# A change to a kernel

A Trainium2 kernel in raw Bass. Each change is traced through the code before it is run; then its result is given, and at the end why.

## The inputs

From the reference program:

~~~python
kernel_name = 'mk_macaron_d1_jaxref_r4_6a38c8'
~~~

The reference program's inputs, by name, type and shape:

~~~text
L0_attn_resid: float32 [2, 1024, 1024]
L0_attn_Wq: float32 [1024, 1024]
L0_attn_Wk: float32 [1024, 256]
L0_attn_Wv: float32 [1024, 256]
L0_attn_Wo: float32 [1024, 1024]
L0_ffn_gate_w: float32 [8, 1024]
L0_ffn_base_w: float32 [1024, 1024]
L0_ffn_base_b: float32 [1024]
L0_ffn_lora_A: float32 [8, 16, 1024]
L0_ffn_lora_B: float32 [8, 1024, 16]
~~~

## The kernel

This version passes the check below. Parts that the changes do not touch are left out, as marked.

~~~python
from contextlib import ExitStack
import numpy as np
import concourse.bass as bass
from concourse import mybir
F32 = mybir.dt.float32
F32R = mybir.dt.float32r
BF16 = mybir.dt.bfloat16
U32 = mybir.dt.uint32
ALU = mybir.AluOpType
ACT = mybir.ActivationFunctionType
P = 128
B, T, D = 2, 1024, 1024
N = B * T
KC = D // P
NT = N // P
HALF = 512
NH, NKV, DH = 32, 8, 32
G = NH // NKV
# ... lines 19 to 24 stand in the diff
def split_products(pe, out, stat_hi, stat_lo, mov_hi, mov_lo, start, stop):
    pe.matmul(out, stat_hi, mov_hi, start=start, stop=False)
    pe.matmul(out, stat_hi, mov_lo, start=False, stop=False)
    return pe.matmul(out, stat_lo, mov_hi, start=False, stop=stop)
def wait_apart(eng, sem, value, passed):
    eng.wait_ge(sem, value)
    eng.sem_inc(passed, 1)
# ... lines 32 to 51 stand in the diff
            wq_hi, wq_lo = prep["wq"]
        if attn:
            wo_hi = sb("wo_hi", [P, KC, D], F32R)
            wo_lo = sb("wo_lo", [P, KC, D], F32R)
            ctxT = sb("ctxT", [P, 2, 2, KC, P], F32R)
        x_ring = sb("x_ring", [P, 4, D], F32)
        half_bias = sb("half_bias", [P, D], F32)
        h = sb("h", [P, D], F32)
        wo_raw = [x_ring[:, 2, :], x_ring[:, 3, :], h[:]]
        hT_hi = sb("hT_hi", [P, 2, KC, P], F32R)
        hT_lo = sb("hT_lo", [P, 2, KC, P], F32R)
# ... lines 63 to 74 left out
        w2 = sb("w2", [P, 1], F32)
        wf1 = sb("wf1", [P, E], F32)
        wf2 = sb("wf2", [P, E], F32)
        w_full = sb("w_full", [P, E, 1], F32)
        low_s = sb("low_s", [P, ER], F32)
        lowT_hi = sb("lowT_hi", [P, P], F32R)
        lowT_lo = sb("lowT_lo", [P, P], F32R)
        ident = sb("ident", [P, P], F32)
# ... lines 83 to 93 stand in the diff
        def raw_count(i):
            return 16 * sum(1 for j in range(i + 1) if j % RAW == i % RAW and items[j][0] != "B")
        x_loaded = [sem(f"x_loaded{s}") for s in range(4)]
        if prep:
            raw_loaded = [sem(f"raw_loaded{s}") for s in range(RAW)]
            b_loaded = sem("b_loaded")
            raw_turned = sem("raw_turned")
            copy_stored = sem("copy_stored")
# ... lines 102 to 115 left out
        w_lo_done = sem("w_lo_done")
# ... lines 117 to 120 left out
        hT_hi_done = sem("hT_hi_done")
        hT_lo_done = sem("hT_lo_done")
        gl_done = sem("gl_done")
        route = sem("route")
        exp_done = sem("exp_done")
        low_ready = sem("low_ready")
        low_turned = sem("low_turned")
        lowT_hi_done = sem("lowT_hi_done")
# ... lines 129 to 134 stand in the diff
        def x_wait(eng, i, u):
            eng.wait_ge(x_loaded[u % 4], (i + u // 4) * 16 + 16)
        def load_x(eng, t, s):
            eng.dma_start(x_ring[:, s, :], x_src[bass.ds(t * P, P), :]).then_inc(x_loaded[s], 16)
        def load_ctx(eng, t, par):
            for part, src in enumerate((attn["ctx_hi"], attn["ctx_lo"])):
                eng.dma_start(ctxT[:, par, part, :, :].bitcast(F32), src[bass.ds(t, 1), :, :, :].rearrange("t c p n -> p (t c) n")).then_inc(ctx_loaded[par], 16)
        def run_tiles(eng, step):
            with eng.Fori(0, NT // 4 - 1, 1) as i:
                for u in range(4):
                    step(i, 4 * i + u, u, 3)
            for u in range(4):
                step(NT // 4 - 1, NT - 4 + u, u, 3 - u)
        def turned_view(n, kind):
            v = turn_ps[n % 2]
            return v[:, :, 0:E] if kind == "gate" else v
        def weight_view(kind, k, part):
# ... lines 152 to 160 stand in the diff
        def wq_piece(part, i, u):
            return flat((wq_hi, wq_lo)[part])[:, bass.ds((4 * i + u) * PIECE, PIECE)]
        block = ctx.enter_context(nc.Block())
        @block.sync
        def _(sp):
            sp.dma_start(ident[:], consts["identity"]).then_inc(const_loaded, 16)
            sp.dma_start(expert[:], consts["expert"]).then_inc(const_loaded, 16)
            if attn:
                load_ctx(sp, 0, 0)
                for k in range(KC):
                    if k >= len(wo_raw):
                        sp.wait_ge(w_lo_done, k - len(wo_raw) + 1)
# ... lines 173 to 175 left out
            for i, (kind, k) in enumerate(items):
                s = i % RAW
                if i == EARLY:
# ... lines 179 to 181 left out
                if kind == "B":
                    with nc.allow_non_contiguous_dma("64-byte runs of lora_B"):
                        for e in range(E):
                            dst = raw[:, s, :].rearrange("p (c e r) -> p c e r", e=E, r=R)[:, :, e, :]
                            ins = sp.dma_start(dst, prep["lora_B"][e].rearrange("(c p) r -> p c r", p=P))
                            ins.then_inc(b_loaded, 16)
                elif kind == "gate":
                    sp.dma_start(raw[0:E, s, :], prep["gate_w"]).then_inc(raw_loaded[s], 16)
                elif kind == "A":
                    sp.dma_start(raw[:, s, :], prep["lora_A"].rearrange("e r d -> (e r) d")).then_inc(raw_loaded[s], 16)
                else:
                    sp.dma_start(raw[:, s, :], prep["base_w"][k * P:(k + 1) * P, :]).then_inc(raw_loaded[s], 16)
            if attn:
                load_x(sp, 1, 1)
            sp.dma_start(half_bias[:], base_b.rearrange("(a n) -> a n", a=1).broadcast_to([P, D])).then_inc(bias_loaded, 16)
            if attn:
                sp.wait_ge(w_lo_done, KC)
# ... lines 199 to 207 stand in the diff
                    load_ctx(sp, t + 2, u % 2)
                if more >= 3:
                    s = (u + 3) % 4
# ... lines 211 to 228 stand in the diff
            pool.sem_inc(stored[3], 16)
            pool.wait_ge(bias_loaded, 16)
            pool.tensor_scalar(half_bias[:], half_bias[:], 0.5, None, ALU.mult).then_inc(bias_ready, 1)
            pool.wait_ge(bias_ready, 1)
            with pool.Fori(0, NT // 4, 1) as i:
                for u in range(4):
                    pool.wait_ge(h_ready, 4 * i + u + 1)
                    pool.tensor_tensor(x_ring[:, u, :], x_ring[:, u, :], half_bias[:], ALU.add).then_inc(bias_added, 1)
                    if prep:
                        pool.wait_ge(wq_hi_done, 4 * i + (u + 1))
                        pool.tensor_tensor(wq_piece(1, i, u), wq_raw[:, u % 2, :], wq_piece(0, i, u).bitcast(F32),
# ... lines 240 to 246 stand in the diff
                pe.sem_inc(wo_added, 2)
            if prep:
                pe.sem_inc(wq_lo_done, 2)
            pe.wait_ge(const_loaded, CONSTS)
            def turn_raw(i):
                kind, s = items[i][0], i % RAW
                if kind == "B":
                    pe.wait_ge(b_loaded, 16 * E)
                else:
                    pe.wait_ge(raw_loaded[s], raw_count(i))
                if i >= 2:
                    pe.wait_ge(w_lo_done, i - 1)
                out = turn_ps[i % 2]
                for c in range(KC):
                    if kind == "gate":
                        last = pe.transpose(out[:, c, 0:E], raw[0:E, s, c * P:(c + 1) * P], ident[0:E, 0:E])
                    else:
                        last = pe.transpose(out[:, c, :], raw[:, s, c * P:(c + 1) * P], ident[:])
                last.then_inc(raw_turned, 1)
# ... lines 266 to 296 stand in the diff
                for half in range(2):
                    pe.wait_ge(wo_added, 2 * t + half + 1)
                    cols = slice(half * HALF, (half + 1) * HALF)
                    for c in range(KC):
                        last = split_products(pe, wo_ps[:, half, :], ctxT[:, par, 0, c, :], ctxT[:, par, 1, c, :],
# ... lines 302 to 308 stand in the diff
                        for half in range(2):
                            cols = slice(half * HALF, (half + 1) * HALF)
                            last = split_products(pe, banks[:, half, :], ctxT[:, t, 0, c, :], ctxT[:, t, 1, c, :],
                                                  wo_hi[:, c, cols], wo_lo[:, c, cols], c == 0, c == KC - 1)
                            if c == KC - 1:
                                last.then_inc(wo_done, 1)
# ... lines 315 to 341 stand in the diff
            def high_weight(i):
                kind, k = items[i]
                act.wait_ge(raw_turned, i + 1)
                act.activation(weight_view(kind, k, 0), turned_view(i, kind), ACT.Copy,
                               scale=0.5 if kind == "base" else 1.0).then_inc(w_hi_done, 1)
            def high_hT(t, par):
                act.wait_ge(h_turned, t + 1)
                act.activation(hT_hi[:, par, :, :], hT_ps, ACT.Copy).then_inc(hT_hi_done, 1)
# ... lines 350 to 357 left out
            for i in range(min(EARLY, len(items))):
                high_weight(i)
            deviation(0)
            for i in range(EARLY, min(TURN_H, len(items))):
                high_weight(i)
            high_hT(0, 0)
            deviation(1)
            for i in range(TURN_H, len(items)):
                high_weight(i)
# ... lines 367 to 373 stand in the diff
                act.activation(lowT_hi[:], lowT_ps, ACT.Copy).then_inc(lowT_hi_done, 1)
                if more >= 2:
                    deviation(t + 2)
                if prep:
                    act.wait_ge(wq_loaded[u % 2], (2 * i + u // 2) * 16 + 16)
                    act.activation(wq_piece(0, i, u), wq_raw[:, u % 2, :], ACT.Copy).then_inc(wq_hi_done, 1)
            run_tiles(act, step)
        @block.vector
        def _(dve):
            def low_weight(i):
                kind, k = items[i]
                src = turned_view(i, kind)
                dve.wait_ge(w_hi_done, i + 1)
                if kind == "base":
                    for c in range(0, KC, 4):
                        last = dve.scalar_tensor_tensor(weight_view(kind, k, 1)[:, c:c + 4, :], src[:, c:c + 4, :], 0.5,
                                                 weight_view(kind, k, 0)[:, c:c + 4, :].bitcast(F32), ALU.mult, ALU.subtract)
                    last.then_inc(w_lo_done, 1)
                else:
                    dve.tensor_tensor(weight_view(kind, k, 1), src, weight_view(kind, k, 0).bitcast(F32),
                                      ALU.subtract).then_inc(w_lo_done, 1)
            def layer_norm(i, t, u):
                x = x_ring[:, u % 4, :]
# ... lines 397 to 400 left out
                for half in range(2):
                    dve.bn_stats(stats[:, half, :], x[:, half * HALF:(half + 1) * HALF]).then_inc(ln_step, 1)
                wait_apart(dve, ln_step, 4 * t + 2, passed)
                dve.bn_aggr(mv[:], stats[:, :, :].rearrange("p a b -> p (a b)")).then_inc(ln_step, 1)
                dve.wait_ge(std_ready, t + 1)
                dve.reciprocal(rstd[:], std[:]).then_inc(ln_step, 1)
                dve.wait_ge(ln_step, 4 * t + 4)
                dve.wait_ge(h_turned, t)
                dve.tensor_scalar(h[:], x, mv[:, 0:1], rstd[:, 0:1], ALU.subtract, ALU.mult).then_inc(h_ready, 1)
            def low_hT(t, par):
# ... lines 411 to 418 stand in the diff
                dve.max_index(top_idx[:], top[:], logits).then_inc(route, 1)
                dve.tensor_tensor(gap[:], top[:, 1:2], top[:, 0:1], ALU.subtract).then_inc(route, 1)
                dve.wait_ge(route, ROUTE * t + 3)
                dve.tensor_copy(idx_f[:], top_idx[:, 0:2]).then_inc(route, 1)
                dve.wait_ge(exp_done, t + 1)
                dve.tensor_scalar(onep[:], expgap[:], 1.0, None, ALU.add).then_inc(route, 1)
                dve.wait_ge(route, ROUTE * t + 5)
                dve.reciprocal(w1[:], onep[:]).then_inc(route, 1)
                dve.wait_ge(route, ROUTE * t + 6)
                dve.tensor_tensor(w2[:], expgap[:], w1[:], ALU.mult).then_inc(route, 1)
                dve.tensor_scalar(wf1[:], expert[:], idx_f[:, 0:1], w1[:, 0:1], ALU.is_equal, ALU.mult).then_inc(route, 1)
                dve.wait_ge(route, ROUTE * t + 8)
                dve.tensor_scalar(wf2[:], expert[:], idx_f[:, 1:2], w2[:, 0:1], ALU.is_equal, ALU.mult).then_inc(route, 1)
                dve.wait_ge(route, ROUTE * t + 9)
                dve.tensor_tensor(w_full[:, :, 0], wf1[:], wf2[:], ALU.add).then_inc(route, 1)
# ... lines 434 to 440 stand in the diff
                for half in range(2):
                    cols = slice(half * HALF, (half + 1) * HALF)
                    dve.wait_ge(wo_done, 2 * t + half + 1)
                    dve.tensor_tensor(x_ring[:, u % 4, cols], banks[:, half, :], x_ring[:, u % 4, cols],
                                      ALU.add).then_inc(wo_added, 1)
            dve.wait_ge(const_loaded, CONSTS)
            if attn:
                for k in range(KC):
                    dve.wait_ge(w_hi_done, k + 1)
                    dve.tensor_tensor(wo_lo[:, k, :], wo_raw[k % len(wo_raw)], wo_hi[:, k, :].bitcast(F32),
                                      ALU.subtract).then_inc(w_lo_done, 1)
                dve.wait_ge(w_lo_done, KC)
                add_projection(0, 0, 0)
            for i in range(min(EARLY, len(items))):
                low_weight(i)
            layer_norm(0, 0, 0)
# ... lines 457 to 469 stand in the diff
                dve.tensor_tensor(lowT_lo[:], lowT_ps, lowT_hi[:].bitcast(F32), ALU.subtract).then_inc(lowT_lo_done, 1)
                if more >= 2:
                    if attn:
# ... lines 473 to 482 stand in the diff
    NCH = T // HALF
    TC = HALF // P
    KV = NKV * DH
    WRAW = 4
    NO = KC + KV // P
    with ExitStack() as ctx:
        def sb(n, shape, dt):
            return ctx.enter_context(nc.sbuf_tensor(f"qkv_{n}", shape, dt))
        def sem(n):
            return ctx.enter_context(nc.semaphore(f"qkv_{n}"))
# ... lines 493 to 496 left out
        hT_hi = sb("hT_hi", [P, NCH, KC, HALF], F32R)
        hT_lo = sb("hT_lo", [P, NCH, KC, HALF], F32R)
        x_ring = sb("x_ring", [P, 2, D], F32)
        h = sb("h", [P, D], F32)
# ... lines 501 to 507 left out
        rot = sb("rot", [P, 2, HALF], F32)
        rope = sb("rope", [P, 2, HALF], F32)
        rope_hi = sb("rope_hi", [P, 2, HALF], F32R)
        rope_lo = sb("rope_lo", [P, 2, HALF], F32R)
        v_out = sb("v_out", [P, 2, KV], F32)
        ident = sb("ident", [P, P], F32)
        ps = ctx.enter_context(nc.psum_tensor("qkv_ps", [P, 8, HALF], F32))
        hT_ps = ps[:, 0:2, :].rearrange("p a (c n) -> p (a c) n", n=P)
# ... lines 516 to 528 left out
        hT_lo_done = sem("hT_lo_done")
# ... lines 530 to 549 left out
        def _(sp):
            sp.dma_start(ident[:], consts["identity"]).then_inc(const_loaded, 16)
            def load_x(t, slot):
                sp.wait_ge(h_ready, t + 1)
                sp.dma_start(x_ring[:, slot, :], x_src[bass.ds(t * P, P), :]).then_inc(x_loaded[slot], 16)
# ... lines 555 to 558 left out
            for j in range(KC):
                if j >= WRAW:
                    sp.wait_ge(wkv_lo_done, j - WRAW + 1)
                for cols, src in ((slice(0, KV), w["Wk"]), (slice(KV, 2 * KV), w["Wv"])):
                    sp.dma_start(wkv_raw[:, j % WRAW, cols], src[j * P:(j + 1) * P, :]).then_inc(wkv_loaded[j % WRAW], 16)
            with sp.Fori(TC // 2, NT // 2, 1) as i:
# ... lines 565 to 567 left out
        def _(pe):
            pe.sem_inc(h_ready, 2)
            pe.sem_inc(cos_done, 4)
            pe.sem_inc(rope_done, 2)
            pe.sem_inc(lo_done, 2)
            pe.sem_inc(v_copied, 2)
            for first_free in (hT_lo_done, h_turned, v_done, ln_step):
                pe.sem_inc(first_free, 1)
            for first_free in out_stored + v_stored:
                pe.sem_inc(first_free, 16)
            pe.wait_ge(const_loaded, 16)
            def turn_h(b, t):
                tile = b * (NCH * TC) + t
                pe.wait_ge(h_ready, tile + 3)
                pe.wait_ge(hT_lo_done, tile + 1)
                for c in range(KC):
                    last = pe.transpose(hT_ps[:, c, :], h[:, c * P:(c + 1) * P], ident[:])
                last.then_inc(h_turned, 1)
            for t in range(TC):
                turn_h(0, t)
            def step(b, ch, more):
                pe.wait_ge(hT_lo_done, b * (NCH * TC) + ((ch + 1) * TC + 1))
                for o in range(NO):
# ... lines 591 to 595 left out
                    cols = slice((o % KC) * P, (o % KC + 1) * P)
                    for c in range(KC):
                        last = split_products(pe, ps[:, 2 + g % 4, :], wh[:, c, cols], wl[:, c, cols],
                                              hT_hi[:, ch, c, :], hT_lo[:, ch, c, :], c == 0, c == KC - 1)
                    last.then_inc(proj_done, 1)
                    if more and o % 2 == 1 and o // 2 < TC:
                        turn_h(b, (ch + 1) * TC + o // 2)
                for s in range(TC):
                    t = ch * TC + s
                    pe.wait_ge(v_copied, b * (NCH * TC) + (t + 1))
                    for c in range(KC):
                        tok = slice(s * P, (s + 1) * P)
                        last = split_products(pe, ps[:, 6 + t % 2, 0:KV], hT_hi[:, ch, c, tok], hT_lo[:, ch, c, tok],
                                              wkv_hi[:, c, KV:2 * KV], wkv_lo[:, c, KV:2 * KV], c == 0, c == KC - 1)
                    last.then_inc(v_done, 1)
            run_chunks(pe, step)
        @block.scalar
        def _(act):
# ... lines 614 to 616 left out
            def high_hT(b, t):
                tile = b * (NCH * TC) + t
                act.wait_ge(h_turned, tile + 2)
                act.activation(hT_hi[:, (t // TC) % NCH, :, (t % TC) * P:(t % TC + 1) * P], hT_ps, ACT.Copy).then_inc(hT_hi_done, 1)
# ... lines 621 to 624 left out
            def store_out(b, g):
                ch, o = g // NO, g % NO
                cols = slice(ch * HALF, (ch + 1) * HALF)
                act.wait_ge(hi_done, b * (NCH * NO) + (g + 1))
                act.wait_ge(lo_done, b * (NCH * NO) + (g + 3))
                for part, buf in enumerate((rope_hi, rope_lo)):
                    q_group = scr[("q_hi", "q_lo")[part]][bass.ds(b * NKV + o % KC, 1), ch, :, :]
                    rows = q_group.rearrange("n r t -> (n r) t") if o < KC \
                        else k_rows[part][bass.ds(b * KV + (o - KC) * P, P), cols]
                    act.dma_start(rows, buf[:, g % 2, :].bitcast(F32)).then_inc(out_stored[g % 2], 16)
            def store_v(b, t):
                act.wait_ge(v_copied, b * (NCH * TC) + (t + 3))
                dst = scr["v"][bass.ds(b * NKV, NKV), t * P:(t + 1) * P, :].rearrange("n t d -> t n d")
# ... lines 638 to 647 left out
            def step(b, ch, more):
# ... lines 649 to 659 left out
                for s in range(TC):
# ... lines 661 to 663 left out
                    act.activation(v_out[:, t % 2, :], ps[:, 6 + t % 2, 0:KV], ACT.Copy).then_inc(v_copied, 1)
# ... lines 665 to 674 left out
        def _(pool):
# ... lines 676 to 685 left out
            with pool.Fori(0, B, 1) as b:
                for g in range(NCH * NO):
                    cols = slice((g // NO) * HALF, (g // NO + 1) * HALF)
                    pool.wait_ge(swapped, b * (NCH * NO) + (g + 1))
                    pool.tensor_tensor(rot[:, g % 2, :], rot[:, g % 2, :], sin[:, cols], ALU.mult).then_inc(sin_done, 1)
# ... lines 691 to 695 left out
        def _(dve):
            def moments(b, t):
                dve.wait_ge(x_loaded[t % 2], b * (NCH * TC * 8) + 16 * (t // 2 + 1))
                dve.wait_ge(ln_step, 4 * (b * (NCH * TC) + t) + 1)
                for half in range(2):
                    dve.bn_stats(stats[:, half, :], x_ring[:, t % 2, half * HALF:(half + 1) * HALF]).then_inc(ln_step, 1)
# ... lines 702 to 704 left out
            def normalize(b, t):
# ... lines 706 to 710 left out
                dve.tensor_scalar(h[:], x_ring[:, t % 2, :], mv[:, 0:1], rstd[:, 0:1], ALU.subtract, ALU.mult).then_inc(h_ready, 1)
            def low_hT(b, t):
                at = (slice(None), (t // TC) % NCH, slice(None), slice((t % TC) * P, (t % TC + 1) * P))
                dve.wait_ge(hT_hi_done, b * (NCH * TC) + (t + 1))
                dve.tensor_tensor(hT_lo[at], hT_ps, hT_hi[at].bitcast(F32), ALU.subtract).then_inc(hT_lo_done, 1)
            def rope_sum(b, g):
                dve.wait_ge(sin_done, b * (NCH * NO) + (g + 1))
                dve.wait_ge(cos_done, b * (NCH * NO) + (g + 5))
                dve.tensor_tensor(rope[:, g % 2, :], rope[:, g % 2, :], rot[:, g % 2, :], ALU.add).then_inc(rope_done, 1)
# ... lines 720 to 727 left out
            def step(b, ch, more):
                cols = slice(ch * HALF, (ch + 1) * HALF)
                for o in range(NO):
                    g = ch * NO + o
                    bank = ps[:, 2 + g % 4, :]
# ... lines 733 to 739 left out
                    dve.tensor_tensor(rope[:, g % 2, :], bank, cos[:, cols], ALU.mult).then_inc(cos_done, 1)
# ... lines 741 to 746 left out
def attention_stage(nc, consts, scr, fw, copy):
    NQ = T // P
    QH = NQ // 2
    RING = 3
    SLOTS = 3
    BANKS = 3
    LATE = 1
    LONG = 384
    PROBS = 4
# ... lines 756 to 762 stand in the diff
        def sb(n, shape, dt):
            return ctx.enter_context(nc.sbuf_tensor(f"at_{n}", shape, dt))
        def sem(n):
            return ctx.enter_context(nc.semaphore(f"at_{n}"))
        qs = sb("qs", [KROWS + 2, RING, 2, G, HALF], F32R)
        ks = sb("ks", [KROWS + 2, RING, T], F32R)
        vs = sb("vs", [P, RING, NQ, DH], F32)
        ones = sb("ones", [P, DH], F32)
        probs = sb("probs", [P, PROBS, G, HALF], F32)
# ... lines 772 to 777 left out
        sums = sb("sums", [P, HALF], F32)
        sumT = sb("sumT", [P, HALF // DH, DH], F32)
        recipT = sb("recipT", [P, HALF // DH, 1], F32)
        recip = sb("recip", [P, HALF], F32)
        ctxn = sb("ctxn", [P, 2, HALF], F32)
        ctx_hi = sb("ctx_hi", [P, 2, HALF], F32R)
        ctx_lo = sb("ctx_lo", [P, 2, HALF], F32R)
        ps = ctx.enter_context(nc.psum_tensor("at_ps", [P, 8, HALF], F32))
        slot_ps = [ps[:, b, :] for b in range(SLOTS)]
        score_ps = [ps[:, SLOTS + b, :] for b in range(BANKS)]
        ctx_ps = ps[:, 6, :]
        sum_ps = ps[:, 7, :]
# ... lines 790 to 793 left out
        fw_loaded = sem("fw_loaded")
# ... lines 795 to 814 left out
        def queries(u):
            half, j = units[u]
            return max(half * HALF, j * P), (half + 1) * HALF
# ... lines 818 to 822 left out
        def row_keys(i, c):
            return min(HALF, (i + 1) * P - c * HALF)
# ... lines 825 to 827 left out
        done, at = 0.0, 0
        for it, wgt in zip(first, weight):
            while at < NU - 1 and sum(room[:at + 1]) / sum(room) < (done + wgt / 2) / sum(weight):
                at += 1
            places[at].append(it)
# ... lines 833 to 837 left out
        def place_items(u, more):
# ... lines 839 to 841 left out
            return [(start + x, it) for x, it in enumerate(places[u])]
        def portions(u, items):
            late = LATE if queries(u)[1] - queries(u)[0] >= LONG else 0
            n = max(len(items) - late, 0)
            return [items[n * g // G:n * (g + 1) // G] for g in range(G)] + [items[n:]]
# ... lines 847 to 853 left out
        def first_step_over(n):
            return not isinstance(n, int) or n > 0
        block = ctx.enter_context(nc.Block())
        def steps(eng, step):
            step(0, 0, 0, 2)
            loops = (NG - 2) // RING
            with eng.Fori(0, loops, 1) as i:
                for r in range(RING):
                    step(RING * i + (r + 1), (r + 1) % RING, i + (r + 2) // RING, 2 if NG - 1 - RING * loops >= 2 else 1)
            for n in range(RING * loops + 1, NG):
                step(n, n % RING, (n + 1) // RING, min(NG - 1 - n, 2))
        @block.sync
        def _(sp):
            for dst, k in ((ident, "identity"), (score_mask, "score_mask")):
                sp.dma_start(dst[:], consts[k]).then_inc(const_loaded, 16)
            def load(n, nm):
                one = bass.ds(n, 1)
                for row, part in enumerate((0, 0, 1)):
                    sp.dma_start(qs[row * DH:(row + 1) * DH, nm, :, :, :].rearrange("p h g t -> p (h g) t").bitcast(F32),
                                 q_src[part][one, :, :, :].rearrange("n d g t -> (n d) g t")).then_inc(stacks_loaded[nm], 16)
                for row, part in enumerate(("k_hi", "k_lo", "k_hi")):
                    sp.dma_start(ks[row * DH:(row + 1) * DH, nm, :].bitcast(F32),
                                 scr[part][one, :, :].rearrange("n d t -> (n d) t")).then_inc(stacks_loaded[nm], 16)
                sp.dma_start(vs[:, nm, :, :],
                             scr["v"][one, :, :].rearrange("n (j p) d -> p (n j) d", p=P)).then_inc(stacks_loaded[nm], 16)
            def load_rows(nm, half, q):
                sp.wait_ge(slot_read, q + (SLOTS + 1))
                for row, src in enumerate((neg_hi, neg_lo)):
                    dst = qs[KROWS + row:KROWS + row + 1, nm, half, :, :].rearrange("p g t -> p (g t)")
                    sp.dma_start(dst.bitcast(F32), src[:, half, :].bitcast(F32)).then_inc(rows_loaded[half], 16)
            def store(n, half):
                sp.wait_ge(clo_done, 2 * n + (half + 3))
                b, kv = n // NKV, n % NKV
                for buf, name in ((ctx_hi, "ctx_hi"), (ctx_lo, "ctx_lo")):
                    dst = scr[name][bass.ds(b * NQ + half * QH, QH), bass.ds(kv, 1), :, :].rearrange("t k p n -> p (t k) n")
                    sp.dma_start(dst, buf[:, half, :].bitcast(F32).rearrange("p (t n) -> p t n", n=P)).then_inc(ctx_stored[half], 16)
# ... lines 890 to 898 stand in the diff
                    sp.wait_ge(unit_done, NU * n + PROBS)
                    load(n + 2, (nm + 2) % RING)
                for part in range(2):
                    sp.dma_start(flat(fw["wt"][part])[:, bass.ds(n * PIECE, PIECE)].bitcast(F32),
                                 copy["wt"][part][:, bass.ds(n * PIECE, PIECE)]).then_inc(fw_loaded, 16)
                if more:
                    load_rows((nm + 1) % RING, 0, SEQ * n + (PRE + position(("turn", 0), more)))
                if first_step_over(n):
                    store(n - 1, 1)
                store(n, 0)
            steps(sp, step)
# ... lines 910 to 916 stand in the diff
            pool.sem_inc(clo_done, 2)
            def mask(n, u):
                tile = probs[:, u % PROBS, :, 0:P]
                wait_apart(pool, exp_done, NU * G * n + (G * (u + 1) + BANKS), passed)
                pool.affine_select(out=tile, in_=tile, compare_op=ALU.is_ge, fill=0.0, base=0,
                                   pattern=[[0, G], [1, P]], channel_multiplier=-1).then_inc(mask_done, 1)
            def divide(n, half):
                pool.wait_ge(recip_done, 2 * n + (half + 2))
# ... lines 925 to 946 left out
            divide(NG - 1, 1)
            low(NG - 1, 1)
        @block.tensor
        def _(pe):
            for count, start in ((slot_read, SLOTS), (exp_done, BANKS), (unit_done, PROBS), (sum_copied, 1), (sum_turned, 1), (recipT_done, 1),
                                 (ctx_copied, 1), (recip_done, 1), (mult_done, 1), (rows_loaded[0], 16),
                                 (rows_loaded[1], 16), (ctx_stored[0], 16), (ctx_stored[1], 16)):
                pe.sem_inc(count, start)
            pe.wait_ge(const_ready, 2)
            pe.wait_ge(const_loaded, 32)
            def slot_item(it, nm, q, slot, all_read=False):
# ... lines 958 to 965 left out
                pe.matmul(out[:, 0:keys], qs[0:KROWS, nm, i // QH, g, (i % QH) * P:(i % QH + 1) * P],
                          ks[0:KROWS, nm, c * HALF:c * HALF + keys], start=True, stop=True).then_inc(slot_filled, 1)
            def scores(n, nm, u, g):
# ... lines 969 to 973 left out
                pe.matmul(score_ps[(u * G + g) % BANKS][:, 0:z - a], ks[:, nm, j * P:(j + 1) * P], qs[:, nm, half, g, a - half * HALF:z - half * HALF],
                          start=True, stop=True).then_inc(scores_done, 1)
            def products(n, nm, u, between):
                half, j = units[u]
                a, z = queries(u)
                at = slice(a - half * HALF, z - half * HALF)
# ... lines 980 to 983 left out
                for bank, stat, copied in ((ctx_ps, vs[:, nm, j, :], ctx_copied), (sum_ps, ones[:], sum_copied)):
# ... lines 985 to 988 left out
                    for g in range(G):
                        last = pe.matmul(bank[g * DH:(g + 1) * DH, at], stat, probs[:, u % PROBS, g, 0:z - a],
                                         start=j == 0, stop=u in LAST)
                last.then_inc(unit_done, 1)
            pe.wait_ge(stacks_loaded[0], LOADS)
            for q, it in enumerate(first):
# ... lines 995 to 1014 left out
        def _(act):
# ... lines 1016 to 1057 left out
            high(NG - 1, 1)
        @block.vector
        def _(dve):
            dve.memset(ks[KROWS:KROWS + 2, :, :].bitcast(F32), 1.0).then_inc(const_ready, 1)
            dve.wait_ge(const_loaded, 32)
            def slot_item(it, n, q, slot):
# ... lines 1064 to 1070 left out
                src = slot_ps[slot][:, 0:keys]
                half, tile = i // QH, i % QH
                own = slice(tile, tile + 1)
# ... lines 1074 to 1079 left out
                dve.tensor_tensor_reduce(out=src, in0=src, in1=mask, scale=1.0, scalar=part_max[:, g, own] if c else -3.0e38,
                                         op0=ALU.add, op1=ALU.max, accum_out=out).then_inc(slot_read, 1)
            def reciprocal(n, half):
# ... lines 1083 to 1091 left out
                dve.transpose(recip[:], recipT[:].broadcast_to([P, HALF // DH, DH])).then_inc(recip_done, 1)
            for q, it in enumerate(first):
# ... lines 1094 to 1103 left out
            reciprocal(NG - 1, 1)
def build(nc, ins, consts, out):
    x = ins["L0_attn_resid"].rearrange("b t d -> (b t) d")
    y = out.rearrange("b t d -> (b t) d")
    raw = {k: ins["L0_ffn_" + k] for k in ("gate_w", "base_w", "lora_A", "lora_B")}
    base_b = ins["L0_ffn_base_b"]
    attn_w = {k: ins["L0_attn_" + k] for k in ("Wk", "Wv")}
    x1 = nc.dram_tensor("x1", (N, D), F32).ap()
    scr = {k: nc.dram_tensor(f"scr_{k}", shape, dt).ap() for k, shape, dt in (
        ("q_hi", (NG, T // HALF, G * DH, HALF), F32), ("q_lo", (NG, T // HALF, G * DH, HALF), F32),
# ... lines 1114 to 1120 stand in the diff
            fw = ffn_weights(nc, inner, "f1")
            ffn_stage(nc, "f1", x, x1, fw, base_b, consts, prep={"wq": wq, "Wq": ins["L0_attn_Wq"], "copy": copy, **raw})
        qkv_stage(nc, x1, wq, attn_w, consts, scr)
    with ExitStack() as ctx:
        fw = ffn_weights(nc, ctx, "f2")
        attention_stage(nc, consts, scr, fw, copy)
        ffn_stage(nc, "f2", x1, y, fw, base_b, consts,
                  attn={"wo": ins["L0_attn_Wo"], "ctx_hi": scr["ctx_hi"], "ctx_lo": scr["ctx_lo"]})
def shape_constants():
# ... lines 1130 to 1144 left out
    return {"identity": np.eye(P, dtype=f), "expert": np.tile(np.arange(E, dtype=f), (P, 1)),
            "rope_cos": np.tile(cos, (P // DH, 1)), "rope_sin": np.tile(sin, (P // DH, 1)),
            "score_mask": score_mask}
def kernel(**inputs):
# ... lines 1149 to 1152 left out
    for group, named in ((ins, inputs), (consts, shape_constants())):
        for k, a in named.items():
# ... lines 1155 to 1157 left out
    out = nc.dram_tensor("out_x", (B, T, D), F32, kind="ExternalOutput").ap()
# ... lines 1159 to 1161 left out
~~~

## The check

Each version is built for the chip and then run in the instruction-level simulator with its race detector on. The run must end, and the outputs must be finite and agree with the reference within bounds. A version can fail by a data race, a semaphore race, a deadlock, NaN or inf, wrong values, a read of memory that it has not written, or a refusal by the build. The simulator fills memory that was never written with NaN and refuses most reads of bytes that still belong to an earlier tile. The race detector takes semaphore waits and drains, with what follows from them, as order. Queue order serves between TensorE's matmuls and transposes, except in the row-tile case below; on another engine it does not order a compute instruction's write after an earlier compute instruction's read, whatever the distance. It also counts as data races, when nothing orders them, two engines on one PSUM bank and 32-partition quadrant, reads included; two matmuls from different row tiles of one tiling mode into one bank and quadrant; and two Pool instructions in which different Q7 cores both read or both write the same 16 partitions, the cores being counted from each operand's start partition. A wait on an engine's compute instruction covers its earlier compute instructions. Most reads of SBUF or PSUM bytes last written under another tensor's name are refused, padding included.

## Change 1, to the kernel above

~~~diff
--- before.py
+++ after.py
@@ -19,6 +19,7 @@
 NG = B * NKV
 E, R = 8, 16
 ER = E * R
+WIDE = D + ER + E
 EPS = 1e-5
 ROUTE = 10
 NEG = -1.0e30
@@ -32,20 +33,20 @@
 def ffn_weights(nc, ctx, name):
     def pair(n, shape):
         return [ctx.enter_context(nc.sbuf_tensor(f"{name}_{n}_{part}", shape, F32R)) for part in ("hi", "lo")]
-    return {"wt": pair("wt", [P, KC, D]),
-            "ag": pair("ag", [P, KC, ER + E]),
+    return {"wt": pair("wt", [P, KC, WIDE]),
             "bt": pair("bt", [P, D])}
 def flat(tile):
     return tile[:, :, :].rearrange("p c n -> p (c n)") if len(tile.shape) == 3 else tile[:, :]
 def ffn_stage(nc, name, x_src, x_dst, fw, base_b, consts, prep=None, attn=None):
     RAW = 4
     PIECE = KC * D // NT
+    COPY = KC * WIDE // NT
     with ExitStack() as ctx:
         def sb(n, shape, dt):
             return ctx.enter_context(nc.sbuf_tensor(f"{name}_{n}", shape, dt))
         def sem(n):
             return ctx.enter_context(nc.semaphore(f"{name}_{n}"))
-        (wt_hi, wt_lo), (ag_hi, ag_lo), (bt_hi, bt_lo) = fw["wt"], fw["ag"], fw["bt"]
+        (wt_hi, wt_lo), (bt_hi, bt_lo) = fw["wt"], fw["bt"]
         if prep:
             raw = sb("raw", [P, RAW, D], F32)
             wq_raw = sb("wq_raw", [P, 2, PIECE], F32)
@@ -83,11 +84,17 @@
         expert = sb("expert", [P, E], F32)
         ps = ctx.enter_context(nc.psum_tensor(f"{name}_ps", [P, 8, HALF], F32))
         hT_ps = ps[:, 0:2, :].rearrange("p a (c n) -> p (a c) n", n=P)
-        ffn_ps = ps[:, 2:4, :]
-        wo_ps = ps[:, 4:6, :]
-        turn_ps = [ps[:, 2 * i:2 * i + 2, :].rearrange("p a (c n) -> p (a c) n", n=P) for i in (1, 2)]
-        gl_ps = ps[:, 6, 0:ER + E]
-        lowT_ps = ps[:, 7, 0:P]
+        PARTS = [slice(0, 400), slice(400, 800), slice(800, D)]
+        def part_ps(part, par):
+            return ps[:, 2 + part + (par if part == 2 else 0), 0:PARTS[part].stop - PARTS[part].start]
+        def gl_ps(par, a, z):
+            at = D - PARTS[2].start
+            return ps[:, 4 + par, at + a:at + z]
+        first_ps = ps[:, 2:4, :]
+        wo_ps = ps[:, 6:8, :]
+        lowT_ps = ps[:, 0, 0:P]
+        last_lora_ps = ps[:, 1, 0:D - PARTS[2].start]
+        turn_ps = [ps[:, 2 * i:2 * i + 2, :].rearrange("p a (c n) -> p (a c) n", n=P) for i in (1, 3)]
         items = ([("gate", 0), ("A", 0), ("B", 0)] + [("base", o) for o in range(KC)]) if prep else []
         EARLY = 2
         TURN_H = 6
@@ -129,6 +136,7 @@
         lowT_lo_done = sem("lowT_lo_done")
         ffn_done = sem("ffn_done")
         ffn_added = sem("ffn_added")
+        last_added = sem("last_added")
         bias_ready = sem("bias_ready")
         bias_added = sem("bias_added")
         stored = [sem(f"stored{s}") for s in range(4)]
@@ -152,9 +160,9 @@
             if kind == "base":
                 return (wt_hi, wt_lo)[part][:, :, k * P:(k + 1) * P]
             if kind == "A":
-                return (ag_hi, ag_lo)[part][:, :, 0:ER]
+                return (wt_hi, wt_lo)[part][:, :, D:D + ER]
             if kind == "gate":
-                return (ag_hi, ag_lo)[part][:, :, ER:ER + E]
+                return (wt_hi, wt_lo)[part][:, :, D + ER:WIDE]
             if kind == "B":
                 return (bt_hi, bt_lo)[part][:, :].rearrange("p (c n) -> p c n", n=P)
             assert False
@@ -199,9 +207,8 @@
             load_x(sp, 2, 2)
             if prep:
                 sp.wait_ge(w_lo_done, len(items))
-                for key in ("ag", "bt"):
-                    for part in range(2):
-                        sp.dma_start(prep["copy"][key][part], flat(fw[key][part]).bitcast(F32)).then_inc(copy_stored, 16)
+                for part in range(2):
+                    sp.dma_start(prep["copy"]["bt"][part], flat(fw["bt"][part]).bitcast(F32)).then_inc(copy_stored, 16)
             def step(i, t, u, more):
                 if attn and more >= 2:
                     sp.wait_ge(wo_done, 2 * t + 2)
@@ -211,18 +218,18 @@
                     sp.wait_ge(stored[s], (i + (u + 3) // 4) * 16 + (16 if s == 3 else 0))
                     load_x(sp, t + 3, s)
                 if prep:
-                    piece = bass.ds((4 * i + u) * PIECE, PIECE)
+                    piece = bass.ds((4 * i + u) * COPY, COPY)
                     sp.wait_ge(wq_lo_done, 4 * i + (u + 1))
                     sp.dma_start(wq_raw[:, u % 2, :], prep["Wq"][bass.ds((2 * i + u // 2) * P, P), (u % 2) * PIECE:(u % 2 + 1) * PIECE]).then_inc(wq_loaded[u % 2], 16)
                     for part in range(2):
                         sp.dma_start(prep["copy"]["wt"][part][:, piece], flat(fw["wt"][part])[:, piece].bitcast(F32)).then_inc(copy_stored, 16)
-                sp.wait_ge(ffn_added, 2 * t + 4)
+                sp.wait_ge(ffn_added, 3 * t + 6)
                 sp.dma_start(x_dst[bass.ds(t * P, P), :], x_ring[:, u, :]).then_inc(stored[u], 16)
             run_tiles(sp, step)
             for s in range(4):
                 sp.wait_ge(stored[s], 16 * (NT // 4) + (16 if s == 3 else 0))
             if prep:
-                sp.wait_ge(copy_stored, 16 * (4 + 2 * NT))
+                sp.wait_ge(copy_stored, 16 * (2 + 2 * NT))
         @block.gpsimd
         def _(pool):
             pool.memset(eps[:], EPS).then_inc(eps_set, 1)
@@ -240,7 +247,7 @@
                                            ALU.subtract).then_inc(wq_lo_done, 1)
         @block.tensor
         def _(pe):
-            pe.sem_inc(ffn_added, 2)
+            pe.sem_inc(ffn_added, 3)
             pe.sem_inc(low_turned, 1)
             pe.sem_inc(ffn_done, 1)
             if attn:
@@ -266,31 +273,37 @@
             def turn_h(t):
                 pe.wait_ge(h_ready, t + 1)
                 pe.wait_ge(hT_lo_done, t)
+                if not isinstance(t, int) or t >= 2:
+                    pe.wait_ge(lowT_lo_done, t - 1)
+                    pe.wait_ge(ffn_added, 3 * t)
                 for c in range(KC):
                     last = pe.transpose(hT_ps[:, c, :], h[:, c * P:(c + 1) * P], ident[:])
                 last.then_inc(h_turned, 1)
-            def low_and_gate(t, par):
-                pe.wait_ge(hT_lo_done, t + 1)
-                pe.wait_ge(low_ready, t)
+            def base(t, par, part):
+                cols = slice(PARTS[part].start, WIDE if part == 2 else PARTS[part].stop)
+                out = ps[:, 2 + part + (par if part == 2 else 0), 0:cols.stop - cols.start]
+                if part < 2:
+                    pe.wait_ge(ffn_added, 3 * t + part + 1)
+                else:
+                    pe.wait_ge(hT_lo_done, t + 1)
+                    if not isinstance(t, int) or t >= 2:
+                        pe.wait_ge(ffn_added, 3 * t)
                 for c in range(KC):
-                    last = split_products(pe, gl_ps, hT_hi[:, par, c, :], hT_lo[:, par, c, :],
-                                          ag_hi[:, c, :], ag_lo[:, c, :], c == 0, c == KC - 1)
-                last.then_inc(gl_done, 1)
-            def base(t, par, half):
-                pe.wait_ge(ffn_added, 2 * t + half + 1)
-                cols = slice(half * HALF, (half + 1) * HALF)
-                for c in range(KC):
-                    split_products(pe, ffn_ps[:, half, :], hT_hi[:, par, c, :], hT_lo[:, par, c, :],
-                                   wt_hi[:, c, cols], wt_lo[:, c, cols], c == 0, False)
-            def turn_low(t):
+                    last = split_products(pe, out, hT_hi[:, par, c, :], hT_lo[:, par, c, :],
+                                          wt_hi[:, c, cols], wt_lo[:, c, cols], c == 0, part == 2 and c == KC - 1)
+                if part == 2:
+                    last.then_inc(gl_done, 1)
+            def turn_low(t, more):
                 pe.wait_ge(low_ready, t + 1)
+                if more:
+                    pe.wait_ge(hT_lo_done, t + 2)
                 pe.transpose(lowT_ps, low_s[:], ident[:]).then_inc(low_turned, 1)
-            def lora(t):
+            def lora(t, par):
                 pe.wait_ge(lowT_lo_done, t + 1)
-                for half in range(2):
-                    cols = slice(half * HALF, (half + 1) * HALF)
-                    split_products(pe, ffn_ps[:, half, :], lowT_hi[:], lowT_lo[:], bt_hi[:, cols], bt_lo[:, cols],
-                                   False, True).then_inc(ffn_done, 1)
+                for part, cols in enumerate(PARTS):
+                    out = part_ps(part, par) if part < 2 else last_lora_ps
+                    split_products(pe, out, lowT_hi[:], lowT_lo[:], bt_hi[:, cols], bt_lo[:, cols],
+                                   part == 2, True).then_inc(ffn_done, 1)
             def project(t, u):
                 par = u % 2
                 pe.wait_ge(ctx_loaded[par], 32 * (t // 2) + 32)
@@ -302,7 +315,7 @@
                                               wo_hi[:, c, cols], wo_lo[:, c, cols], c == 0, c == KC - 1)
                     last.then_inc(wo_done, 1)
             if attn:
-                for t, banks in enumerate((wo_ps, ffn_ps)):
+                for t, banks in enumerate((wo_ps, first_ps)):
                     pe.wait_ge(ctx_loaded[t], 32)
                     for c in range(KC):
                         pe.wait_ge(w_lo_done, c + 1)
@@ -315,27 +328,24 @@
             for i in range(min(TURN_H, len(items))):
                 turn_raw(i)
             turn_h(0)
-            if prep:
-                turn_raw(TURN_H)
-                pe.wait_ge(w_lo_done, EARLY)
-            low_and_gate(0, 0)
-            for i in range(TURN_H + 1, len(items)):
+            for i in range(TURN_H, len(items)):
                 turn_raw(i)
             if prep:
                 pe.wait_ge(w_lo_done, len(items))
+            base(0, 0, 2)
             if attn:
                 pe.wait_ge(wo_added, 2 + 4)
             def step(i, t, u, more):
                 if more >= 1:
                     turn_h(t + 1)
                 base(t, u % 2, 0)
-                turn_low(t)
+                turn_low(t, more >= 1)
                 if attn and more >= 2:
                     project(t + 2, u + 2)
                 base(t, u % 2, 1)
-                lora(t)
+                lora(t, u % 2)
                 if more >= 1:
-                    low_and_gate(t + 1, (u + 1) % 2)
+                    base(t + 1, (u + 1) % 2, 2)
             run_tiles(pe, step)
         @block.scalar
         def _(act):
@@ -367,7 +377,7 @@
             def step(i, t, u, more):
                 act.wait_ge(route, ROUTE * t + 3)
                 act.activation(expgap[:], gap[:], ACT.Exp).then_inc(exp_done, 1)
-                act.wait_ge(ffn_done, 2 * t + 1)
+                act.wait_ge(ffn_done, 3 * t + 1)
                 if more >= 1:
                     high_hT(t + 1, (u + 1) % 2)
                 act.wait_ge(low_turned, t + 2)
@@ -411,8 +421,8 @@
                 dve.wait_ge(hT_hi_done, t + 1)
                 dve.tensor_tensor(hT_lo[:, par, :, :], hT_ps, hT_hi[:, par, :, :].bitcast(F32),
                                   ALU.subtract).then_inc(hT_lo_done, 1)
-            def routing(t):
-                logits = gl_ps[:, ER:ER + E]
+            def routing(t, par):
+                logits = gl_ps(par, ER, ER + E)
                 wait_apart(dve, gl_done, t + 1, passed)
                 dve.max(top[:], logits).then_inc(route, 1)
                 wait_apart(dve, route, ROUTE * t + 1, passed)
@@ -434,7 +444,7 @@
                 dve.wait_ge(route, ROUTE * t + 10)
                 dve.wait_ge(low_turned, t + 1)
                 dve.tensor_tensor(low_s[:].rearrange("p (e r) -> p e r", r=R),
-                                  gl_ps[:, 0:ER].rearrange("p (e r) -> p e r", r=R),
+                                  gl_ps(par, 0, ER).rearrange("p (e r) -> p e r", r=R),
                                   w_full[:].broadcast_to([P, E, R]), ALU.mult).then_inc(low_ready, 1)
             def add_projection(i, t, u, banks=wo_ps):
                 x_wait(dve, i, u)
@@ -457,13 +467,13 @@
             for i in range(EARLY, min(TURN_H, len(items))):
                 low_weight(i)
             if attn:
-                add_projection(0, 1, 1, ffn_ps)
+                add_projection(0, 1, 1, first_ps)
             low_hT(0, 0)
             layer_norm(0, 1, 1)
             for i in range(TURN_H, len(items)):
                 low_weight(i)
             def step(i, t, u, more):
-                routing(t)
+                routing(t, u % 2)
                 if more >= 1:
                     low_hT(t + 1, (u + 1) % 2)
                 dve.wait_ge(lowT_hi_done, t + 1)
@@ -473,10 +483,15 @@
                         add_projection(i, t + 2, u + 2)
                     layer_norm(i, t + 2, u + 2)
                 dve.wait_ge(bias_added, t + 1)
-                for half in range(2):
-                    cols = slice(half * HALF, (half + 1) * HALF)
-                    dve.wait_ge(ffn_done, 2 * t + (half + 2))
-                    dve.tensor_tensor(x_ring[:, u, cols], ffn_ps[:, half, :], x_ring[:, u, cols],
+                dve.wait_ge(gl_done, t + 1)
+                dve.tensor_tensor(x_ring[:, u, PARTS[2]], part_ps(2, u % 2), x_ring[:, u, PARTS[2]],
+                                  ALU.add).then_inc(last_added, 1)
+                for part, cols in enumerate(PARTS):
+                    dve.wait_ge(ffn_done, 3 * t + (part + 2))
+                    if part == 2:
+                        dve.wait_ge(last_added, t + 1)
+                    src = part_ps(part, u % 2) if part < 2 else last_lora_ps
+                    dve.tensor_tensor(x_ring[:, u, cols], src, x_ring[:, u, cols],
                                       ALU.add).then_inc(ffn_added, 1)
             run_tiles(dve, step)
 def qkv_stage(nc, x_src, wq, w, consts, scr):
@@ -756,7 +771,7 @@
     AHEAD = 2
     KROWS = 3 * DH
     LOADS = 7 * 16
-    PIECE = KC * D // NG
+    PIECE = KC * WIDE // NG
     ROW_LOADS = 2 * 16
     SCALE = float(DH) ** -0.5
     with ExitStack() as ctx:
@@ -890,9 +905,8 @@
             load(0, 0)
             load(1, 1)
             load_rows(0, 0, at_a)
-            for key in ("ag", "bt"):
-                for part in range(2):
-                    sp.dma_start(flat(fw[key][part]).bitcast(F32), copy[key][part]).then_inc(fw_loaded, 16)
+            for part in range(2):
+                sp.dma_start(flat(fw["bt"][part]).bitcast(F32), copy["bt"][part]).then_inc(fw_loaded, 16)
             def step(n, nm, _, more):
                 load_rows(nm, 1, SEQ * n + (PRE + position(TURN_B, more)))
                 if more >= 2:
@@ -910,7 +924,7 @@
             store(NG - 1, 1)
             for half in range(2):
                 sp.wait_ge(ctx_stored[half], 32 * NG + 16)
-            sp.wait_ge(fw_loaded, 16 * (4 + 2 * NG))
+            sp.wait_ge(fw_loaded, 16 * (2 + 2 * NG))
         @block.gpsimd
         def _(pool):
             pool.memset(ones[:], 1.0).then_inc(const_ready, 1)
@@ -1114,7 +1128,7 @@
         ("k_hi", (NG, DH, T), F32), ("k_lo", (NG, DH, T), F32), ("v", (NG, T, DH), F32),
         ("ctx_hi", (NT, NKV, P, P), F32), ("ctx_lo", (NT, NKV, P, P), F32))}
     copy = {k: [nc.dram_tensor(f"copy_{k}_{part}", (P, n), F32).ap() for part in ("hi", "lo")]
-            for k, n in (("wt", KC * D), ("ag", KC * (ER + E)), ("bt", D))}
+            for k, n in (("wt", KC * WIDE), ("bt", D))}
     with ExitStack() as ctx:
         wq = [ctx.enter_context(nc.sbuf_tensor(f"wq_{part}", [P, KC, D], F32R)) for part in ("hi", "lo")]
         with ExitStack() as inner:
~~~

### Trace

1. Hunks in order, facts only.
- `WIDE = D + ER + E` = 1160. The `ag` pair folds into `wt`, now [P, 8, 1160].
- `COPY = KC * WIDE // NT` = 9280/16 = 580; `PIECE` stays 512 for Wq.
- PSUM map: hT_ps banks 0-1, lowT_ps bank 0, last_lora_ps bank 1, parts 0 and 1 in banks 2 and 3, part 2 plus low/gate logits in bank 4+par, wo_ps banks 6-7, first_ps banks 2-3, turn_ps banks 2-3 and 6-7.
- New semaphore `last_added`; weight_view offsets; copies of `ag` dropped.
- SP waits: `ffn_added` 3t+6, `copy_stored` 16*(2+2*NT).
- PE: seed 3; turn_h, base, turn_low, lora and the prologue order.
- ACT: `ffn_done` 3t+1.
- DVE: routing(par), gl_ps(par, ...), the split adds.
- Attention: PIECE 580, `fw_loaded` 16*(2+2*NG); DRAM copy size 8*1160.

2. Shapes. Parts are 400, 400 and 224 columns. Part 2 in `base` covers columns 800:1160, 360 columns or 1440 bytes, inside one 2 KiB bank. `gl_ps` has `at` = 224: A at 224..352, gate at 352..360. The weights put A at D..D+ER, which is 1024-800 = 224, and the gate at 352. Both agree. `bt` columns follow PARTS and end at 1024.

3. Copies. 16 pieces of 580 cover 9280 in the first stage, and NG = 16 pieces of 580 cover it in attention. DMA counts are bt 2 + wt 32 on each side, matching 2+2*NT and 2+2*NG. Before any copy starts, SP waits `w_lo_done, len(items)`, so every wt column including A and gate is complete. SBUF: 9280 words replace 8192+1088 words, so there is no growth.

4. Is every semaphore count right? `ffn_added` starts at 3 and reaches 3t+6 after tile t. Base part 0 waits 3t+1 (tile t-1 part 0 added) and part 1 waits 3t+2. Tile 0: 1 and 2, met by the seed. Tile 7: 22 and 23, where tile 6 moves the count from 21 to 24. Tile 15: 46 and 47. The store waits 3t+6: 6 for t=0, 51 for t=15, the final value. `ffn_done` starts at 1, and DVE waits 3t+2, 3t+3, 3t+4; ACT waits 3t+1, all three loras of tile t-1.

5. Bank 4+par. Removed: `pe.wait_ge(low_ready, t)` of low_and_gate. Does anything now protect the logits? Tile T reuses the bank of T-2, and base(T, par, 2) waits `ffn_added, 3 * t` = 3+3(T-1), which is all adds of T-2. The third add sits behind `dve.wait_ge(last_added, t + 1)`, so the part-2 read is complete, and max, max_index and the low_s product are earlier DVE instructions. For T=1 the loop form waits 3, already seeded, and bank 5 has had no earlier use. For T=0, bank 4 is untouched, since turn_ps left banks 4-5.

6. Bank 0 now alternates between hT and lowT. turn_low(t) writes it after `hT_lo_done, t + 2`, so low_hT(t+1) has read it, and that instruction itself waited on ACT's hT_hi_done. turn_h(T) waits `lowT_lo_done, t - 1`: at T=2 this is 1, DVE's read of lowT(0), which followed `lowT_hi_done`. At T=1 the value is 0 and nothing is pending. The last tile calls turn_low with more false; hT(15) was read before base(15,1,2) passed `hT_lo_done, 16`. lowT(14) is behind `low_ready` 16, since DVE issued lowT_lo(14) before it.

7. Bank 1: the hT upper half against last_lora_ps. lora(t) comes after turn_low(t), so hT(t+1) has been read by both engines. turn_h(T) waits `ffn_added, 3 * t`, covering the last_lora read of T-2; the lora of T-1 has not yet been issued then. Tile 15 has no turn_h(16): does lora(15) overwrite tile 14's last_lora while DVE reads it? turn_low(15) waits `low_ready` 16, incremented by a DVE instruction after tile 14's third add, and a wait on an engine's compute instruction covers its earlier compute instructions. No overlap. ACT's high_hT(t+1) reads banks 0-1 only after turn_h(t+1), which already waited for DVE's bank 1 read of t-1.

8. Accumulation bits. Per the Trainium skill's PSUM page, a first matmul clears the bits of its whole bank in the quadrants written. Base part 0 starts in bank 2, and lora continues there without start. Between them come a transpose in bank 0, project in 6-7 and part 1 in bank 3. None touches bank 2, and nothing but the lora touches bank 3 after part 1. The part-2 lora starts afresh in bank 1, while the base sum for those columns lies in bank 4+par and is added separately. Result: base + lora + x, complete.

9. x_ring for columns 800:1024. The first add waits `bias_added, t + 1`, and Pool waited `h_ready`, so all readers of x in layer_norm are finished. The second add waits for `last_added`. Adds 0 and 1 touch other columns. Each DVE add has one PSUM operand and one SBUF operand, which is legal.

10. hT_hi and lowT buffers. high_hT(t+1) overwrites the parity of t-1; `ffn_done, 3t+1` follows all base and lora matmuls of t-1. lowT_hi follows in the same ACT step. DVE's low halves wait on the ACT increments.

11. Prologue with prep. PE: turn_raw 0..5, turn_h(0), turn_raw 6..10, wait w_lo_done 11, base(0,0,2). turn_raw(6) needs w_lo_done 5, which DVE gives before low_hT(0). turn_raw(7) needs 6, and DVE's low_weight(5) also precedes low_hT. turn_raw(8) needs 7, low_weight(6), which comes after layer_norm(1); that needs h_turned 1 and deviation(1), both available. ACT high_weight(6) follows deviation(1). No cycle. Banks 2-3 are free for base(0,0,0) through w_lo_done 11.

12. Prologue with attn. Tile 1's projection is in banks 2-3, read before `wo_added, 6`; base part 0 stands after that wait. base(0,0,2) precedes it but writes bank 4. project(2) writes 6-7 after wo_added 5 and 6.

13. Steady cycle, t=5. PE turn_h(6) needs h_ready 7 and ffn_added 18 (the end of DVE step 4, which needs lora(4), already issued). ACT high_hT(6) needs ffn_done 16 and h_turned 7. DVE routing(5) needs gl_done 6, issued at the end of PE step 4, and low_turned 6. Then low_hT(6), then turn_low(5) passes with low_ready 6 and hT_lo_done 7. ACT and DVE make lowT; project(7) follows turn_low, and DVE add_projection(7) gets its wo_done. layer_norm(7) needs h_turned 7, given. DVE's adds wait on lora(5), which only needs lowT_lo_done 6. The ring progresses.

14. Old names: `ffn_ps`, `ag_hi` and tensor use of `gl_ps` have no printed remainder. The ffn lines left out include declarations, waits and deviation; nothing printed ties them to the removed names.

15. Weighing: no fault was found. The riskiest new access is lora(15) writing bank 1 after tile 14's last_lora_ps read, closed by `pe.wait_ge(low_ready, t + 1)`. For the other tiles, `pe.wait_ge(ffn_added, 3 * t)` in turn_h closes it. The forecast is a pass.

Verdict before the run: it passes the check (chance of passing: 88 in 100).

### Result

The version passed the check.

## Why change 1 passed

A near version read memory that it had not written, or went out of bounds:

~~~text
RuntimeError: Attempt to read data for sbuf tensor f1_wt_hi (id: 8) accessed memory that's partially uninitialized
~~~

From that version to this one (the hunks that bear on the fault; 5 others are left out):

~~~diff
--- before.py
+++ after.py
@@ -325,12 +329,9 @@
                 turn_raw(i)
             turn_h(0)
-            if prep:
-                turn_raw(TURN_H)
-                pe.wait_ge(w_lo_done, EARLY)
-            base(0, 0, 2)
-            for i in range(TURN_H + 1, len(items)):
+            for i in range(TURN_H, len(items)):
                 turn_raw(i)
             if prep:
                 pe.wait_ge(w_lo_done, len(items))
+            base(0, 0, 2)
             if attn:
                 pe.wait_ge(wo_added, 2 + 4)
~~~

The easiest place to break is the prologue of the prep stage. `base(0, 0, 2)` now multiplies by `wt` columns 800 to 1159. The gate and A items write columns 1024 to 1159. Columns 800 to 1023 come from base items k = 6 and 7, which write 768:896 and 896:1024 and are items 9 and 10, the last of 11.

The rule comes from the check and the message: a matmul's read of bytes never written, as here of `wt`, is refused. Here `pe.wait_ge(w_lo_done, len(items))` stands before `base(0, 0, 2)`. It means 11 low halves are done, and each `low_weight` first waited for its high half in `w_hi_done`.

The near version issued `base(0, 0, 2)` after `pe.wait_ge(w_lo_done, EARLY)`, a count of 2 that covers only gate and A. At most items 0 to 6 had been transposed by then, so base 6 and 7 could not exist in `f1_wt_hi`. The message names that tensor as "partially uninitialized", which fits a slice whose last 136 columns may be written and whose first 224 are not. It does not name the instruction; `base(0, 0, 2)` is the likely reader.

The new bank, `last_added` and the extra `ffn_added` wait of change 1 are not tied to this message. Their separate effect is not run.

On a chip. No chip run of this version is shown, and a pass in the simulator leaves that open.

The trace in hindsight. The forecast was right. Step 11 comes nearest to the deciding place: it lists turn_raw 6..10, the wait for 11, then `base(0,0,2)`, but uses the order only to test for a cycle and for free banks 2-3. Step 3 uses the SP wait of 11 for the copies. No step says which items write the columns that `base(0, 0, 2)` reads, and step 15 puts the risk in bank 1 instead. The bank 1 account in step 7 holds: `ffn_added` 3T covers the reads of tile T-2, and `low_ready` 16 covers tile 14. The result settles the doubts about banks 0, 1 and 4+par and about the ring in step 13 for the simulator. Step 14 rested partly on lines left out.

To carry over. When separate weight tensors are merged and a matmul's column range widens, list which prologue item writes each column and check that the wait before the first matmul counts the last of them, not just the items the old operand needed.
